# A change to a kernel

A Trainium2 kernel in raw Bass. Each change is traced through the code before it is run; then its result is given, and at the end why.

## The inputs

From the reference program:

~~~python
kernel_name = 'mk_gps_d2_gnn_r16_c71a63'
~~~

The reference program's inputs, by name, type and shape:

~~~text
x: float32 [625, 512]
src: int32 [20000]
dst: int32 [20000]
edge_weight: float32 [20000]
L0_gnn_weight: float32 [512, 512]
L0_mix_Wq: float32 [512, 512]
L0_mix_bq: float32 [512]
L0_mix_Wk: float32 [512, 512]
L0_mix_bk: float32 [512]
L0_mix_Wv: float32 [512, 512]
L0_mix_bv: float32 [512]
L0_mix_Wp: float32 [512, 512]
L0_mix_bp: float32 [512]
L0_ffn_ln1_g: float32 [512]
L0_ffn_ln1_b: float32 [512]
L0_ffn_Wq: float32 [512, 512]
L0_ffn_bq: float32 [512]
L0_ffn_Wk: float32 [512, 512]
L0_ffn_bk: float32 [512]
L0_ffn_Wv: float32 [512, 512]
L0_ffn_bv: float32 [512]
L0_ffn_Wo: float32 [512, 512]
L0_ffn_bo: float32 [512]
L0_ffn_gate_W: float32 [512, 8]
L0_ffn_gate_b: float32 [8]
L0_ffn_W1: float32 [8, 512, 2048]
L0_ffn_b1: float32 [8, 2048]
L0_ffn_W2: float32 [8, 2048, 512]
L0_ffn_b2: float32 [8, 512]
L1_gnn_Wq: float32 [2, 512, 512]
L1_gnn_bq: float32 [2, 512]
L1_gnn_Wk: float32 [2, 512, 512]
L1_gnn_Wv: float32 [2, 512, 512]
L1_gnn_Wo: float32 [2, 512, 512]
L1_gnn_bo: float32 [2, 512]
L1_gnn_W1: float32 [2, 128, 512]
L1_gnn_b1: float32 [2, 128]
L1_gnn_W2: float32 [2, 512, 128]
L1_gnn_b2: float32 [2, 512]
L1_gnn_g1: float32 [2, 512]
L1_gnn_beta1: float32 [2, 512]
L1_gnn_g2: float32 [2, 512]
L1_gnn_beta2: float32 [2, 512]
L1_gnn_ln_g: float32 [512]
L1_gnn_ln_b: float32 [512]
L1_mix_qkv_weight: float32 [1536, 512]
L1_mix_proj_weight: float32 [512, 512]
L1_mix_proj_bias: float32 [512]
L1_ffn_Wg: float32 [512, 8]
L1_ffn_W1: float32 [8, 512, 128]
L1_ffn_b1: float32 [8, 128]
L1_ffn_W2: float32 [8, 128, 512]
L1_ffn_b2: float32 [8, 512]
~~~

## The kernel

This version passes the check below. Parts that the changes do not touch are left out, as marked.

~~~python
from contextlib import ExitStack
import concourse.bass as bass
from concourse import mybir
F32 = mybir.dt.float32
BF16 = mybir.dt.bfloat16
FP16 = mybir.dt.float16
I32 = mybir.dt.int32
U32 = mybir.dt.uint32
F32R = mybir.dt.float32r
ALU = mybir.AluOpType
ACT = mybir.ActivationFunctionType
AX = mybir.AxisListType.X
N = 625
D = 512
P = 128
KC = D // P
NC = 5
NP = N // NC
EDGES = 20000
ET = EDGES // NP
GT = 6
KG = -(-ET // GT)
TP = ET + GT - 1
DW = 32
NW = -(-N // DW)
SW = N + 3
EX = 8
FF = 2048
FC = FF // P
TT = 64
MAXT = (N + EX * (TT - 1)) // TT
KT = -(-N // TT)
F1 = 128
HD = 64
PAIRS = D // (2 * HD)
ASCALE = HD ** -0.5
HALF = [(0, 312), (312, 313)]
PART = [(0, 2 * NP), (2 * NP, 3 * NP)]
WMIN = 64
SPLIT = [slice(0, 112), slice(112, NP)]
NO_EDGE = 1.0e30
EPS = 1e-5
COLS = {}
# ... lines 44 to 50 left out
NCOL = _n
ROWS = {n: i for i, n in enumerate(
    ["mix_bk", "mix_bv", "mix_bp", "ffn_bv", "ffn_bo", "ln1_g", "ln1_b", "ln_g", "ln_b", "proj_b"])}
RING = [("gnnW", "hp"), ("mixWq", "mq"), ("mixWk", "mk"), ("mixWv", "mv"), ("mixWp", "mM"), ("ffnWo", "ao"),
        ("gnnWo0", "wo0"), ("m1k", "nk"), ("m1q", "nq"), ("gnnWo1", "wo1"), ("m1v", "nv"), ("m1p", "nM")]
STAGES = {
# ... lines 57 to 64 left out
def staggered(product, turned):
    return [(product, 0), (product, 1), (product, 2), (turned, 0), (product, 3), (turned, 1), (product, 4),
            (turned, 2), (turned, 3), (turned, 4)]
ORDER = ["xnT0", "hp", "mq", "mk", "mv", "cntR", "mkv", "mks", "mM", "mz", "agg", staggered("mp", "yT"),
         6, staggered("ao", "tT"), "gate0", "rank", "last", "xnT1", 6, "wo0", "nk", "ffa0", "ffb0", "nq", "nks", "nz",
         6, "wo1", "nv", "nkv", "ffa1", "ffb1", "nM", [("np", 0)], "gN", [("np", c) for c in range(1, NC)], "zT", "gate1", "h1a", "pb", "h1b", "o1"]
UNIT = []
POS = {}
SLOT = {}
OWNER = {}
COUNT = {s: k for s, (k, _) in STAGES.items()}
# ... lines 76 to 86 left out
def bank_owner(stage, i):
    n = SLOT[stage, i] - 8
    while n >= 0 and n not in OWNER:
        n -= 8
    return OWNER[n] if n >= 0 else None
def freed_count(engine, unit):
    return sum(e == engine for e in UNIT[:unit + 1])
def build(nc, ins, out):
    ctx = ExitStack()
    with ctx:
        def sem(name):
            return ctx.enter_context(nc.semaphore(name))
        def sb(name, shape, dt=F32):
            return ctx.enter_context(nc.sbuf_tensor(name, shape, dt))
# ... lines 101 to 106 left out
        onesf = sb("onesf", [P, P])
# ... lines 108 to 115 left out
        small = sb("small", [P, 688])
# ... lines 117 to 119 left out
        AR = EW1_SIZE + 30893
        arena = sb("arena", [P, AR])
        def at(off, p, *dims):
            n = 1
            for d in dims:
                n *= d
            v = arena[0:p, off:off + n]
            if len(dims) == 2:
                return v.rearrange("p (a b) -> p a b", b=dims[1])
            if len(dims) == 3:
                return v.rearrange("p (a b c) -> p a b c", b=dims[1], c=dims[2])
            return v
# ... lines 132 to 137 left out
        T1, T2, T3 = [at(o_T + i * KC * N, P, KC, N) for i in range(3)]
        N1, N2, N3 = [at(o_N + i * NC * D, NP, NC, D) for i in range(3)]
        WT = at(o_N + 2 * NC * D, NP, NC, N)
# ... lines 141 to 196 left out
        PT = at(o_p, NP, 2 * NC, 2 * NP)
# ... lines 198 to 208 left out
        GN = at(o_A + 3600, NP, NC, D)
# ... lines 210 to 230 left out
        PB = take(P, 2, N)
        hb = take(P, 2, 4, 320)
        h1T = at(o_T + KC * N, P, EX, N)
        psum = ctx.enter_context(nc.psum_tensor("psum", [P, 8 * 512], F32))
        def bank(b, p, w, off=0):
            return psum[0:p, 512 * b + off:512 * b + off + w]
        xs_dram = nc.dram_tensor("token_rows", [(MAXT + 2) * TT, D], F32, kind="Internal").ap()
        ys_dram = nc.dram_tensor("expert_rows", [MAXT * TT, D], F32, kind="Internal").ap()
# ... lines 239 to 245 left out
        ln_var, ln_sd, ln_out = sem("ln_var"), sem("ln_sd"), sem("ln_out")
# ... lines 247 to 256 left out
        token_rows, x_biased = sem("token_rows"), sem("x_biased")
        diag_small = sem("diag_small")
        first_hot, iota_done, slot_wide, slot_turned, last_ready = (
            sem("first_hot"), sem("iota_done"), sem("slot_wide"), sem("slot_turned"), sem("last_ready"))
        x_gathered, y_scaled = sem("x_gathered"), sem("y_scaled")
        idx_ready, scale_5 = sem("idx_ready"), sem("scale_5")
        x_bp, y_bo = sem("x_bp"), sem("y_bo")
        mask_max, mask_ln, mask_out = sem("mask_max"), sem("mask_ln"), sem("mask_out")
        nbq_ready = sem("nbq_ready")
        A = []
# ... lines 267 to 273 left out
        M = {n: sem(f"moe_{n}") for n in (
# ... lines 275 to 281 left out
        def full(eng, stage, i):
            eng.wait_ge(unit_full, POS[stage, i % COUNT[stage]] + 1)
        def stage_out(eng, stage, upto=None):
            e = STAGES[stage][1]
            eng.wait_ge(freed_a if e == "a" else freed_v, freed_count(e, POS[stage, (upto or COUNT[stage]) - 1]))
        def unit_bank(stage, i):
            return SLOT[stage, i] % 8
        def out_sem(stage, i):
            return freed_a if STAGES[stage][1] == "a" else freed_v
# ... lines 291 to 294 left out
        def window_ranges(engine):
            _, values = nc.values_load_multi_w_load_instructions(bounds[0:1, 0:NW], engines=[engine], min_val=1,
                                                                 max_val=NW * KG * 16384 + 64 * ET + KG)
            return values
        def tile_range(eng, packed):
            return (eng.snap((packed >> 6) & 255, min_val=0, max_val=ET - 1), eng.snap(packed & 63, min_val=1, max_val=KG),
                    eng.snap(packed >> 14, min_val=0, max_val=(NW - 1) * KG))
        @block.sync
        def _(sp):
            sp.dma_start(srci, ins["src"]).then_inc(ld_edges, 16)
            sp.dma_start(dsti, ins["dst"]).then_inc(ld_edges, 16)
            sp.dma_start(wgt, ins["edge_w"]).then_inc(ld_edges, 16)
            for p in SPLIT:
# ... lines 308 to 317 left out
            def ring_load(n):
                full(sp, RING[n - 2][1], -1)
                sp.dma_start(ring[n % 2], ins[RING[n][0]]).then_inc(ld_ring[n % 2], 16)
            def attention_loads(a, name, between=lambda: None):
                s = A[a]
                def load(i):
                    if i:
                        sp.wait_ge(s["proj"], 6 * (i - 1) + 4)
                    sp.dma_start(aw[:, 0:1], ins[name][i][:, 0:1]).then_inc(s["wq"], 16)
                    sp.dma_start(aw[:, 1:2], ins[name][i][:, 1:2]).then_inc(s["wk"], 16)
                    if i:
                        sp.wait_ge(s["proj"], 6 * (i - 1) + 6)
                    sp.dma_start(aw[:, 2:3], ins[name][i][:, 2:3]).then_inc(s["wv"], 16)
# ... lines 331 to 342 left out
            def att0_between():
                ring_load(5)
            attention_loads(0, "att0", att0_between)
            def first_weights(buf, expert):
                sp.dma_start(EW1[buf], ins["moeW1"][expert]).then_inc(M[f"first{buf}"], 16)
            def second_weights(buf, expert):
                sp.dma_start(EW2[buf], ins["moeW2"][expert]).then_inc(M[f"second{buf}"], 16)
                for q in range(2):
                    sp.dma_start(eb2[buf][q * TT:(q + 1) * TT, :],
                                 ins["moe_b2"][expert, q * (D // 2):(q + 1) * (D // 2)].partition_broadcast(TT)
                                 ).then_inc(M[f"second{buf}"], 16)
# ... lines 354 to 371 left out
            def ff_loads(l):
                sp.dma_start(ffW1[:], ins[f"ffW1_{l}"]).then_inc(ld_ff, 16)
                sp.dma_start(ffW2[:], ins[f"ffW2_{l}"]).then_inc(ld_ff, 16)
            def later_loads():
                for n in range(6, 8):
                    ring_load(n)
                ff_loads(0)
                sp.wait_ge(ln_out, 4 * NC)
                sp.dma_start(l1W1, ins["l1W1"]).then_inc(l1w, 16)
                sp.dma_start(l1W2, ins["l1W2"]).then_inc(l1w, 16)
            attention_loads(1, "att1", later_loads)
            def later_loads_2():
                for n in range(8, 11):
                    ring_load(n)
                full(sp, "ffb0", -1)
                ff_loads(1)
# ... lines 388 to 396 left out
        def _(pool):
            def head_blocks(hd, ready, n):
                blocks = lambda t: t[:].rearrange("p (b d) -> p b d", d=hd)
                pool.affine_select(out=blocks(diag), in_=blocks(onesf), compare_op=ALU.is_gt, fill=0.0, base=1,
                                   pattern=[[-hd, P // hd], [0, hd]], channel_multiplier=1).then_inc(ready, 1)
                pool.wait_ge(ready, n)
                pool.affine_select(out=blocks(diag), in_=blocks(diag), compare_op=ALU.is_gt, fill=0.0, base=hd,
                                   pattern=[[hd, P // hd], [0, hd]], channel_multiplier=-1).then_inc(ready, 1)
            pool.memset(ident[:], 0.0).then_inc(consts, 1)
            pool.memset(onesf[:], 1.0).then_inc(consts, 1)
            pool.wait_ge(consts, 2)
            pool.affine_select(out=ident[:], in_=ident[:], compare_op=ALU.not_equal, fill=1.0, base=0,
# ... lines 409 to 411 left out
            pool.iota(iota_w[:, :], [[1, NW]], base=0, channel_multiplier=0,
                      allow_small_or_imprecise_dtypes=True).then_inc(consts, 1)
            pool.iota(iota_t[:, 0, :], [[1, ET]], base=1, channel_multiplier=0,
                      allow_small_or_imprecise_dtypes=True).then_inc(consts, 1)
            pool.iota(iota_t[:, 1, :], [[-1, ET]], base=ET, channel_multiplier=0,
                      allow_small_or_imprecise_dtypes=True).then_inc(consts, 1)
            pool.iota(iota_dst[:, :], [[1, DW]], base=0, channel_multiplier=0,
                      allow_small_or_imprecise_dtypes=True).then_inc(consts, 1)
            pool.iota(iota_src[:, :], [[1, SW + 1]], base=0, channel_multiplier=0,
                      allow_small_or_imprecise_dtypes=True).then_inc(consts, 1)
            pool.memset(zero_bf, 0.0).then_inc(consts, 1)
            pool.memset(small[:, 612:613], 1.0e-15)
# ... lines 424 to 429 left out
            for w in range(NW):
# ... lines 431 to 435 left out
                pool.tensor_tensor(WT[:, :, DW * w:DW * w + n], p3[:, :, 0, 0:n], p3[:, :, 2, 0:n],
                                   ALU.add).then_inc(wt_out, 1)
            pool.wait_ge(ln_out, NC)
            pool.wait_ge(ld_rows, 32)
            for c in range(NC):
                pool.tensor_tensor(xres[:, c, :], xres[:, c, :], row("mix_bp"), ALU.add).then_inc(x_bp, 1)
            pool.wait_ge(consts, 16)
            for t in range(MAXT + 2):
                pool.dma_start(xs_dram[t * TT:(t + 1) * TT, :], zero_rows_sb).then_inc(
                    zero_rows if t <= MAXT else M["st"], 16)
                if t < MAXT:
                    pool.dma_start(ys_dram[t * TT:(t + 1) * TT, :], zero_rows_sb).then_inc(zero_rows, 16)
            full(pool, "yT", -1)
            head_blocks(32, diag_small, 1)
            for c in range(NC):
                pool.tensor_tensor(N1[:, c, :], N1[:, c, :], row("ffn_bo"), ALU.add).then_inc(y_bo, 1)
            for c in range(NC):
                full(pool, "tT", c)
                pool.tensor_tensor(tokens[:, c, :], N3[:, c, :], row("ln1_g"), ALU.mult).then_inc(token_rows, 1)
                pool.wait_ge(token_rows, 2 * c + 1)
                pool.tensor_tensor(tokens[:, c, :], tokens[:, c, :], row("ln1_b"), ALU.add).then_inc(token_rows, 1)
            pool.iota(slot_iota, [[1, TT]], base=0, channel_multiplier=0,
                      allow_small_or_imprecise_dtypes=True).then_inc(iota_done, 1)
            for q in range(2):
                pool.wait_ge(iota_done, q + 1)
                pool.iota(small[q * TT:(q + 1) * TT, 613:614], [[0, 1]], base=0, channel_multiplier=1,
                          allow_small_or_imprecise_dtypes=True).then_inc(iota_done, 1)
            pool.wait_ge(token_rows, 2 * NC)
            pool.wait_ge(zero_rows, 16 * (2 * MAXT + 1))
            pool.wait_ge(M["st"], 16)
            pool.wait_ge(idx_ready, 1)
            for c in range(NC):
                pool.indirect_dma_start(
                    out=xs_dram, out_offset=bass.IndirectOffsetOnAxis(ap=idx[:, c:c + 1], axis=0),
                    in_=tokens[:, c, :], in_offset=None).then_inc(scattered, 16)
            pool.wait_ge(scattered, 16 * NC)
            pool.dma_start(xs, xs_dram[TT:2 * TT, :]).then_inc(M["xs"], 16)
            pool.wait_ge(slots_ready, 1)
            stored_tiles = pool.value_load(tiles[0:1, 2, 1:2], min_val=EX - 1, max_val=MAXT - 1)
            with pool.Fori(0, stored_tiles) as g:
# ... lines 476 to 489 left out
            for c in range(NC):
                pool.wait_ge(y_scaled, c + 1)
                pool.tensor_tensor(xres[:, c, :], yg[:, c, :], xres[:, c, :], ALU.add).then_inc(x_gathered, 1)
            pool.wait_ge(ln_out, 4 * NC)
            for n, name in enumerate(["ln_b", "proj_b"]):
                for c in range(NC):
# ... lines 496 to 499 left out
        def _(pe):
            def take_bank(stage, i):
                n = bank_owner(stage, i)
                if n is not None:
                    e = UNIT[n]
                    pe.wait_ge(freed_a if e == "a" else freed_v, freed_count(e, n))
                return unit_bank(stage, i)
            def turn_chunk(stage, src, c):
                b = take_bank(stage, c)
                for k in range(KC):
                    mm = pe.transpose(bank(b, P, NP, NP * k), src[:, c, k * P:(k + 1) * P], ident[0:NP, 0:NP])
                mm.then_inc(unit_full, 1)
            def rows_to_cols(stage, src, ready):
                for c in range(NC):
                    ready(c)
                    turn_chunk(stage, src, c)
            def ring_ready(n):
                pe.wait_ge(ld_ring[n % 2], 16 * (n // 2 + 1))
            def product_chunk(stage, srcT, w, c):
                b = take_bank(stage, c)
                for k in range(KC):
                    mm = pe.matmul(bank(b, NP, D), srcT[:, k, c * NP:(c + 1) * NP], w[:, k, :],
                                   start=(k == 0), stop=(k == KC - 1))
                mm.then_inc(unit_full, 1)
            def product_rows(stage, srcT, n):
                ring_ready(n)
                for c in range(NC):
                    product_chunk(stage, srcT, ring[n % 2], c)
            def product_cols(stage, srcT, n, also=lambda b: None):
                ring_ready(n)
                for m in range(KC):
                    for h, (o, w) in enumerate(HALF):
                        b = take_bank(stage, 2 * m + h)
                        also(b)
                        for k in range(KC):
                            mm = pe.matmul(bank(b, P, w), ring[n % 2][:, k, m * P:(m + 1) * P],
                                           srcT[:, k, o:o + w], start=(k == 0), stop=(k == KC - 1))
                        mm.then_inc(unit_full, 1)
# ... lines 538 to 547 left out
            pe.wait_ge(range_cols, 1)
            pe.matmul(bank(5, NW, WMIN), upper[0:NW, 0:NW], w_loops, start=True, stop=True).then_inc(range_cum, 1)
            rows_to_cols("xnT0", N1, lambda c: pe.wait_ge(ln_out, c + 1))
            stage_out(pe, "xnT0")
            pe.wait_ge(range_cols, 2)
            pe.matmul(bank(4, 1, WMIN), w_cols[:, 2:3], ident[0:NW, 0:WMIN],
                      start=True, stop=True).then_inc(range_rows, 1)
            product_rows("hp", T1, 0)
            pe.wait_ge(range_ready, 1)
            ranges = window_ranges(mybir.EngineType.PE)
            def window_banks(w):
                return 512 * (2 * (w % 4))
# ... lines 560 to 586 left out
            def window_out(b):
                w = NW - 4 + b // 2
                pe.wait_ge(parts_out, w + 1)
# ... lines 590 to 600 left out
            def key_values(stage, kr, vr):
                b = take_bank(stage, 0)
                for m in range(KC):
                    for c in range(NC):
                        mm = pe.matmul(bank(b, P, P, P * m), vr[:, c, m * P:(m + 1) * P], kr[:, c, m * P:(m + 1) * P],
                                       start=(c == 0), stop=(c == NC - 1))
                mm.then_inc(unit_full, 1)
            def key_sums(stage, kr):
                b = take_bank(stage, 0)
                for m in range(KC):
                    for c in range(NC):
                        mm = pe.matmul(bank(b, P, P, P * m), kr[:, c, m * P:(m + 1) * P], onesf[0:NP, :],
                                       start=(c == 0), stop=(c == NC - 1))
                mm.then_inc(unit_full, 1)
            def denominators(stage, qT):
                for m in range(KC):
                    for h, (o, w) in enumerate(HALF):
                        b = take_bank(stage, 2 * m + h)
                        pe.matmul(bank(b, P, w), k_blocks[:, m, :], qT[:, m, o:o + w],
                                  start=True, stop=True).then_inc(unit_full, 1)
            def folded_weights(stage, n):
                ring_ready(n)
                for m in range(KC):
                    b = take_bank(stage, m)
                    pe.matmul(bank(b, P, D), kv_blocks[:, m, :], ring[n % 2][:, m, :],
                              start=True, stop=True).then_inc(unit_full, 1)
            stage_out(pe, "mk")
            stage_out(pe, "mv")
# ... lines 629 to 644 left out
            def turned_when_normal(stage, src, n, c):
                pe.wait_ge(ln_out, n * NC + c + 1)
                turn_chunk(stage, src, c)
            for c in range(NC):
# ... lines 649 to 653 left out
            stage_out(pe, "yT")
            def attention(a, srcT, early):
                s = A[a]
                def projection(i, n):
# ... lines 658 to 714 left out
                def context(u):
                    i, c = divmod(u, NC)
                    pe.wait_ge(s["pTc"], 3 * u + 3)
                    if c == 0:
                        pe.wait_ge(s["vc"], 2 * i + 2)
                    for j in range(NC):
                        for h in range(2):
                            mm = pe.matmul(psum[h * HD:(h + 1) * HD, 5 * 512 + 256:5 * 512 + 256 + NP],
                                           vv[i % 2][:, j, h * HD:(h + 1) * HD],
                                           PT[:, u % 2 * NC + j, h * NP:(h + 1) * NP],
                                           start=(j == 0), stop=(j == NC - 1))
                    mm.then_inc(s["av"], 1)
# ... lines 727 to 748 left out
            def early_ao(c, ctx):
                if c == 0:
                    ring_ready(5)
                pe.wait_ge(ctx, (PAIRS - 1) * NC + c + 1)
                product_chunk("ao", T2, ring[5 % 2], c)
            attention(0, T1, early_ao)
            turned_when_normal("tT", N3, 2, 0)
            pe.wait_ge(A[0]["ctx"], PAIRS * NC)
            pe.wait_ge(ld_const, 16 * 5)
            def gate_chunk(b, srcT, W, c):
                for k in range(KC):
                    mm = pe.matmul(bank(b, NP, WMIN, WMIN * c), srcT[:, k, c * NP:(c + 1) * NP],
                                   W[:, k * EX:k * EX + WMIN], start=(k == 0), stop=(k == KC - 1))
                return mm
            product_chunk("ao", T2, ring[5 % 2], 3)
            turned_when_normal("tT", N3, 2, 1)
            gate_bank = take_bank("gate0", 0)
            stage_out(pe, "tT", 1)
            gate_chunk(gate_bank, T3, gateW, 0)
            product_chunk("ao", T2, ring[5 % 2], 4)
            for c in range(2, NC):
                turned_when_normal("tT", N3, 2, c)
                stage_out(pe, "tT", c)
                gate_chunk(gate_bank, T3, gateW, c - 1)
            stage_out(pe, "tT")
            gate_chunk(gate_bank, T3, gateW, NC - 1).then_inc(unit_full, 1)
            pe.wait_ge(gates_ready, 1)
            b = take_bank("rank", 0)
            onehot = small[0:NP, 640:688]
            pe.matmul(bank(b, NP, EX * (NC + 1)), upper[:], onehot, start=True, stop=False, skip_group_check=True)
            for d in range(1, NC + 1):
                mm = pe.matmul(bank(b, NP, EX * (NC + 1 - d), EX * d), onesf[0:NP, 0:NP],
                               onehot[:, 0:EX * (NC + 1 - d)], start=False, stop=(d == NC), skip_group_check=True)
            mm.then_inc(unit_full, 1)
            pe.wait_ge(first_hot, 1)
            for k4 in range(KC):
                for c in range(NC):
                    mm = pe.matmul(bank(5, P, TT, TT * k4), N3[:, c, k4 * P:(k4 + 1) * P], slot_hot[:, c, :],
                                   start=(c == 0), stop=(c == NC - 1))
            mm.then_inc(M["xsT"], 1)
            pe.wait_ge(slot_wide, 1)
            for c in range(NC):
                mm = pe.matmul(psum[:, 6 * 512 + (c // 4) * 512 + (c % 4) * NP:6 * 512 + (c // 4) * 512 + (c % 4 + 1) * NP],
                               slot_rows[:, c, :], ident[0:NP, 0:NP], start=True, stop=True)
            mm.then_inc(slot_turned, 1)
            pe.wait_ge(slots_ready, 1)
            pe.nop().then_inc(M["y"], 1)
            def tile_columns(n):
                pe.wait_ge(M["xs"], n * 16)
                pe.matmul(bank(5, P, TT), xs[:, 0:P], ident[0:TT, 0:TT], start=True, stop=True)
                for k4 in range(1, KC):
                    mm = pe.transpose(bank(5, P, TT, TT * k4), xs[:, k4 * P:(k4 + 1) * P], ident[0:TT, 0:TT])
                mm.then_inc(M["xsT"], 1)
# ... lines 802 to 839 left out
            for c in range(NC):
                for q in range(2):
                    b = take_bank("last", 2 * c + q)
                    pe.matmul(bank(b, NP, D // 2), last_hot[q * TT:(q + 1) * TT, c * NP:(c + 1) * NP],
                              ys[q * TT:(q + 1) * TT, :], start=True, stop=True).then_inc(unit_full, 1)
            rows_to_cols("xnT1", N2, lambda c: pe.wait_ge(ln_out, 3 * NC + c + 1))
            stage_out(pe, "xnT1")
            for l in range(2):
                def out_unit(n):
                    m, (o, w) = n % KC, PART[n // KC]
                    b = take_bank(f"wo{l}", n)
                    for k in range(KC):
                        mm = pe.matmul(bank(b, P, w), ring[(6 + 3 * l) % 2][:, k, m * P:(m + 1) * P], T3[:, k, o:o + w],
                                       start=(k == 0), stop=(k == KC - 1))
                    mm.then_inc(unit_full, 1)
                def early_out(n, ctx):
                    if n == 0:
                        ring_ready(6 + 3 * l)
                        pe.wait_ge(ctx, (PAIRS - 1) * NC + 2)
                    out_unit(n)
# ... lines 860 to 913 left out
            def hidden(stage, first):
                for n in range(COUNT[stage]):
                    f, h = divmod(first + n, 2)
                    o, w = HALF[h]
                    b = take_bank(stage, n)
                    for k in range(KC):
                        mm = pe.matmul(bank(b, P, w), l1W1[:, k, f * P:(f + 1) * P], T1[:, k, o:o + w],
                                       start=(k == 0), stop=(k == KC - 1))
                    mm.then_inc(unit_full, 1)
# ... lines 923 to 934 left out
            for c in range(NC):
                b = take_bank("o1", c)
                for f in range(EX):
                    if c == 0:
                        pe.wait_ge(h_out, 2 * f + 2)
                    pe.matmul(bank(b, NP, D), h1T[:, f, c * NP:(c + 1) * NP], l1W2[:, f, :], start=(f == 0), stop=False)
                pe.matmul(bank(b, NP, D), twos[:], b2rows[:], start=False, stop=True).then_inc(unit_full, 1)
        @block.scalar
        def _(act):
            def chunk_view(b):
                return bank(b, P, KC * NP).rearrange("p (k n) -> p k n", k=KC)
            def cols_out(stage, dst):
                for c in range(NC):
                    full(act, stage, c)
                    act.activation(dst[:, :, c * NP:(c + 1) * NP], chunk_view(unit_bank(stage, c)),
                                   ACT.Copy).then_inc(freed_a, 1)
            def rows_out(stage, dst, func=ACT.Copy):
                for c in range(NC):
                    full(act, stage, c)
                    act.activation(dst[:, c, :], bank(unit_bank(stage, c), NP, D), func).then_inc(freed_a, 1)
            def deviation(n):
                act.wait_ge(ln_var, NC * (n + 1))
                act.activation(small[0:NP, 40:45], small[0:NP, 30:35], ACT.Sqrt).then_inc(ln_sd, NC)
            def chunk_deviation(n, c):
                act.wait_ge(ln_var, NC * n + c + 1)
                act.activation(small[0:NP, 40 + c:41 + c], small[0:NP, 30 + c:31 + c], ACT.Sqrt).then_inc(ln_sd, 1)
            def chunk_cols_out(stage, dst, c):
                full(act, stage, c)
                act.activation(dst[:, :, c * NP:(c + 1) * NP], chunk_view(unit_bank(stage, c)),
                               ACT.Copy).then_inc(freed_a, 1)
# ... lines 965 to 975 left out
            def feature_exps(units):
                for n in units:
                    act.wait_ge(fm_min, n + 1)
                    p, w = (P, HALF[n % 2][1]) if n < 8 else (NP, D)
                    act.activation(fm[0:p, 1, 0:w], fm[0:p, 0, 0:w], ACT.Exp).then_inc(fm_exp, 1)
# ... lines 981 to 985 left out
            act.wait_ge(M["st"], 16)
            def folded_out(stage, dst):
                for m in range(KC):
                    full(act, stage, m)
                    act.activation(dst[:, m, :], bank(unit_bank(stage, m), P, D), ACT.Copy).then_inc(freed_a, 1)
            act.wait_ge(wt_out, NW)
            folded_out("mM", Mw[0])
# ... lines 993 to 996 left out
            chunk_cols_out("yT", T1, NC - 1)
            def attention(a, bk, early=lambda c: None):
                s = A[a]
                def projected(i, n):
                    act.wait_ge(s["proj"], 6 * i + n + 1)
                    o, w = HALF[n // 2]
                    src = bank(6 + n % 2, P, w)
                    if n in (0, 3):
                        act.activation(qt[i % 2][:, o:o + w], src, ACT.Identity, bias=nbq[:, i + a * KC:i + a * KC + 1],
                                       scale=-ASCALE).then_inc(s["qk"], 1)
                    elif bk:
                        act.activation(kt[i % 2][:, o:o + w], src, ACT.Identity, bias=col(bk, i)).then_inc(s["qk"], 1)
                    else:
                        act.activation(kt[i % 2][:, o:o + w], src, ACT.Copy).then_inc(s["qk"], 1)
                def exponentials(u):
                    for h in range(2):
                        act.wait_ge(s["max"], 2 * u + h + 1)
                        n = 2 * (u % 3) + h
                        act.activation(Sx[u % 3][h], Sx[u % 3][h], ACT.Exp, bias=small[0:NP, 80 + n:81 + n], scale=-1.0,
                                       accum_out=small[0:NP, 120 + n:121 + n]).then_inc(s["exp"], 1)
                def turned_out(u):
                    if u >= 2:
                        act.wait_ge(s["av"], u - 1)
                    for h in range(2):
                        act.wait_ge(s["pT"], 3 * u + h + 1)
                        act.activation(PT[:, u % 2 * NC:u % 2 * NC + 4, h * NP:(h + 1) * NP],
                                       bank(3 + h, NP, 4 * NP).rearrange("p (j n) -> p j n", j=4),
                                       ACT.Copy).then_inc(s["pTc"], 1)
                    act.wait_ge(s["pT"], 3 * u + 3)
                    act.activation(PT[:, u % 2 * NC + 4, :], bank(5, NP, 2 * NP), ACT.Copy).then_inc(s["pTc"], 1)
                act.activation(small[0:1, 95 + a:96 + a], onesf[0:1, 0:1], ACT.Exp)
                for n in range(4):
                    projected(0, n)
                exponentials(0)
                exponentials(1)
                for u in range(PAIRS * NC):
                    i, c = divmod(u, NC)
                    if u >= PAIRS * NC - 2:
                        early(u - (PAIRS * NC - 1))
                    if u:
                        turned_out(u - 1)
                    if u + 2 < PAIRS * NC:
                        exponentials(u + 2)
                    if i + 1 < PAIRS:
                        for n in ((0, 1), (2,), (3,), (), ())[c]:
                            projected(i + 1, n)
                early(1)
                turned_out(PAIRS * NC - 1)
            act.wait_ge(ld_const, 16 * 5)
            act.wait_ge(nbq_ready, 3)
            def early_deviation(c):
                if c < 0:
                    act.activation(small[0:1, 98:99], onesf[0:1, 0:1], ACT.Sqrt)
                else:
                    chunk_deviation(2, c)
            attention(0, "ffn_bk", early_deviation)
            def token_cols(c):
                full(act, "tT", c)
                for k in range(KC):
                    i_ = act.activation(T3[:, k, c * NP:(c + 1) * NP], bank(unit_bank("tT", c), P, NP, NP * k),
                                        ACT.Identity, bias=col("ln1_b", k), scale=col("ln1_g", k))
                i_.then_inc(freed_a, 1)
# ... lines 1059 to 1089 left out
            def batch_deviation(n):
                act.wait_ge(bn_var, n + 1)
                act.activation(small[:, 40:44], small[:, 30:34], ACT.Sqrt).then_inc(bn_sd, 1)
# ... lines 1093 to 1117 left out
            def scaled_rows(c):
                act.wait_ge(scale_5, c + 1)
                act.activation(N1[:, c, :], xres[:, c, :], ACT.Identity, bias=small[0:NP, 65 + c:66 + c],
                               scale=small[0:NP, 60 + c:61 + c]).then_inc(ln_out, 1)
            for c in range(NC):
                chunk_deviation(5, c)
# ... lines 1124 to 1151 left out
        def _(ve):
            done = [0]
            def link(ins_):
                done[0] += 1
                ins_.then_inc(dve, 1)
                ve.wait_ge(dve, done[0])
            def chunk_stats(src, c):
                return ve.bn_stats(small[0:NP, 6 * c:6 * c + 6], src[:, c, :])
            def norm_moments():
                for c in range(NC):
                    i_ = ve.bn_aggr(small[0:NP, 50 + 2 * c:52 + 2 * c], small[0:NP, 6 * c:6 * c + 6])
                link(i_)
                mv = small[0:NP, 50:60].rearrange("p (c t) -> p c t", t=2)
                ve.tensor_scalar(small[0:NP, 30:35], mv[:, :, 1], EPS, None, ALU.add).then_inc(ln_var, NC)
            def norm_scales(n):
                ve.wait_ge(ln_sd, NC * (n + 1))
                link(ve.reciprocal(small[0:NP, 60:65], small[0:NP, 40:45]))
            def chunk_moments(src, c):
                mv = small[0:NP, 50 + 2 * c:52 + 2 * c]
                link(chunk_stats(src, c))
                link(ve.bn_aggr(mv, small[0:NP, 6 * c:6 * c + 6]))
                ve.tensor_scalar(small[0:NP, 30 + c:31 + c], mv[:, 1:2], EPS, None, ALU.add).then_inc(ln_var, 1)
            def chunk_normal(n, src, dst, c):
                rstd = small[0:NP, 60 + c:61 + c]
                ve.wait_ge(ln_sd, NC * n + c + 1)
                link(ve.reciprocal(rstd, small[0:NP, 40 + c:41 + c]))
                ve.tensor_scalar(dst[:, c, :], src[:, c, :], small[0:NP, 50 + 2 * c:51 + 2 * c], rstd,
                                 ALU.subtract, ALU.mult).then_inc(ln_out, 1)
            def norm_apply(n, src, dst):
                mv = small[0:NP, 50:60].rearrange("p (c t) -> p c t", t=2)
                norm_scales(n)
                for c in range(NC):
                    i_ = ve.tensor_scalar(dst[:, c, :], src[:, c, :], mv[:, c, 0:1], small[0:NP, 60 + c:61 + c],
                                          ALU.subtract, ALU.mult)
                    i_.then_inc(ln_out, 1)
            def layer_norm(n, src, dst):
                norm_moments()
                norm_apply(n, src, dst)
# ... lines 1190 to 1282 left out
            def mask_count(c):
                full(ve, "cntR", 2 * c + 1)
                o = 512 * unit_bank("cntR", 2 * c) + 12
                ve.tensor_scalar(lnc[c % 2], psum[0:NP, o:o + N], 1.0, None, ALU.max).then_inc(mask_max, 1)
                ve.tensor_scalar(cnt_adj[:, c, :], psum[0:NP, o:o + N], 0.5, NO_EDGE, ALU.is_lt,
                                 ALU.mult).then_inc(freed_v, 2)
            mask_count(0)
            for c in range(NC):
                if c + 1 < NC:
                    mask_count(c + 1)
                ve.wait_ge(mask_ln, c + 1)
                ve.wait_ge(freed_v, freed_count("v", POS["cntR", 2 * c + 1]))
                ve.tensor_tensor(cnt_adj[:, c, :], cnt_adj[:, c, :], lnc[c % 2], ALU.subtract).then_inc(mask_out, 1)
                ve.wait_ge(mask_out, c + 1)
            def diagonal_blocks(stage, dst):
                full(ve, stage, 0)
                ve.tensor_tensor(dst, bank(unit_bank(stage, 0), P, KC * P).rearrange("p (m n) -> p m n", m=KC),
                                 diag[:].unsqueeze(1).to_broadcast([P, KC, P]), ALU.mult).then_inc(freed_v, 1)
            def add_chunk(stage, base, ready, n, total, dst, c):
                full(ve, stage, c)
                ve.wait_ge(ready, c + 1)
                ve.tensor_tensor(total[:, c, :], bank(unit_bank(stage, c), NP, D), base[:, c, :],
                                 ALU.add).then_inc(freed_v, 1)
                ve.wait_ge(freed_v, freed_count("v", POS[stage, c]))
                chunk_moments(total, c)
                if c:
                    chunk_normal(n, total, dst, c - 1)
                if c == NC - 1:
                    chunk_normal(n, total, dst, c)
            diagonal_blocks("mkv", kv_blocks)
            diagonal_blocks("mks", k_blocks)
            for n in range(8):
                m, h = divmod(n, 2)
                o, w = HALF[h]
                z = fm[:, n % 2, 0:w]
                full(ve, "mz", n)
                link(ve.reciprocal(z, bank(unit_bank("mz", n), P, w)))
                ve.tensor_tensor(T2[:, m, o:o + w], T2[:, m, o:o + w], z, ALU.mult).then_inc(freed_v, 1)
            for c in range(NC):
                full(ve, "agg", c)
                ve.wait_ge(x_bp, c + 1)
                i_ = ve.scalar_tensor_tensor(xres[:, c, :], bank(unit_bank("agg", c), NP, D), 0.0, xres[:, c, :],
                                             ALU.max, ALU.add)
                i_.then_inc(freed_v, 1)
            stage_out(ve, "agg")
            for c in range(NC):
                add_chunk("mp", xres, x_bp, 1, xres, N1, c)
            for a, name in enumerate(["ffn_bq", "bq0", "bq1"]):
                ve.tensor_scalar(nbq[:, a * KC:(a + 1) * KC], cols[:, COLS[name][0]:COLS[name][0] + KC], -ASCALE,
                                 None, ALU.mult).then_inc(nbq_ready, 1)
            def attention(a, bv, dst, early=lambda c: None):
                s = A[a]
                def values(i, n):
                    ve.wait_ge(s["proj"], 6 * i + n + 1)
                    c, w = (0, 3) if n == 4 else (3, 2)
                    src_ = bank(6 + n % 2, NP, P * w).rearrange("p (c d) -> p c d", d=P)
                    if bv:
                        b_ = rows[:, ROWS[bv], i * P:(i + 1) * P].unsqueeze(1).to_broadcast([NP, w, P])
                        ve.tensor_tensor(vv[i % 2][:, c:c + w, :], src_, b_, ALU.add).then_inc(s["vc"], 1)
                    else:
                        ve.tensor_copy(vv[i % 2][:, c:c + w, :], src_).then_inc(s["vc"], 1)
                def largest(u):
                    ve.wait_ge(s["score"], u + 1)
                    if u >= 3:
                        ve.wait_ge(s["pT"], 3 * (u - 2))
                    for h, o in ((0, 0), (1, 1536 - N)):
                        n = 2 * (u % 3) + h
                        mask = cnt_adj[:, u % NC, :] if a else zero_col.to_broadcast([NP, N])
                        ve.tensor_tensor_reduce(Sx[u % 3][h], psum[0:NP, o:o + N], mask, 1.0, NO_EDGE / 10, ALU.add,
                                                ALU.min, small[0:NP, 80 + n:81 + n]).then_inc(s["max"], 1)
                def scaled(u):
                    n = 2 * (u % 3)
                    total, inv = small[0:NP, 120 + n:122 + n], small[0:NP, 140 + n:142 + n]
                    ve.wait_ge(s["exp"], 2 * u + 2)
                    ve.tensor_scalar(total, total, 1.0e-16, None, ALU.add).then_inc(s["sum"], 1)
                    ve.wait_ge(s["sum"], 2 * u + 1)
                    ve.reciprocal(inv, total).then_inc(s["sum"], 1)
                    ve.wait_ge(s["sum"], 2 * u + 2)
                    for h in range(2):
                        ve.tensor_scalar(Sx[u % 3][h], Sx[u % 3][h], inv[:, h:h + 1], None,
                                         ALU.mult).then_inc(s["prob"], 1)
                def context_out(u):
                    i, c = divmod(u, NC)
                    ve.wait_ge(s["av"], u + 1)
                    ve.tensor_copy(dst[:, i, c * NP:(c + 1) * NP],
                                   psum[:, 5 * 512 + 256:5 * 512 + 256 + NP]).then_inc(s["ctx"], 1)
                largest(0)
                values(0, 4)
                largest(1)
                values(0, 5)
                scaled(0)
                for u in range(PAIRS * NC):
                    i, c = divmod(u, NC)
                    if u + 1 < PAIRS * NC:
                        scaled(u + 1)
                    if u + 2 < PAIRS * NC:
                        largest(u + 2)
                    if i + 1 < PAIRS and c >= 3:
                        values(i + 1, c + 1)
                    if u >= PAIRS * NC - 2:
                        early(u - (PAIRS * NC - 2))
                    if u:
                        context_out(u - 1)
                early(2)
                context_out(PAIRS * NC - 1)
            attention(0, "ffn_bv", T2, lambda c: add_chunk("ao", N1, y_bo, 2, N2, N3, c))
            for c in (3, 4):
                add_chunk("ao", N1, y_bo, 2, N2, N3, c)
            lg = small[0:NP, 160:200].rearrange("p (c e) -> p c e", e=EX)
            ex = small[0:NP, 240:280].rearrange("p (c e) -> p c e", e=EX)
            one = small[0:NP, 640:680].rearrange("p (c e) -> p c e", e=EX)
            tmp = small[0:NP, 280:320].rearrange("p (c e) -> p c e", e=EX)
            mx = small[0:NP, 320:325]
            sm = small[0:NP, 325:330]
            gw = small[0:NP, 330:335]
            v5 = small[0:NP, 335:340]
            bc = lambda x: x.unsqueeze(2).to_broadcast([NP, NC, EX])
            def exp_gates(stage, n, bias):
                full(ve, stage, 0)
                v = bank(unit_bank(stage, 0), NP, NC * WMIN).rearrange("p (c e) -> p c e", e=WMIN)[:, :, 0:EX]
                if bias:
                    i_ = ve.tensor_tensor(lg, v, gate_b[:].unsqueeze(1).to_broadcast([NP, NC, EX]), ALU.add)
                else:
                    i_ = ve.tensor_copy(lg, v)
                i_.then_inc(freed_v, 1)
                ve.wait_ge(freed_v, freed_count("v", POS[stage, 0]))
                link(ve.tensor_reduce(mx, lg, AX, ALU.max))
                ve.tensor_tensor(lg, lg, bc(mx), ALU.subtract).then_inc(gl_in, 1)
                ve.wait_ge(gl_out, n)
                link(ve.tensor_reduce(sm, ex, AX, ALU.add))
            exp_gates("gate0", 1, True)
            link(ve.reciprocal(gw, sm))
            e8 = small[0:NP, 340:348]
            for e in range(EX):
                i_ = ve.memset(e8[:, e:e + 1], float(EX - e))
            i_ = ve.memset(small[0:NP, 680:688], 0.0)
            link(i_)
            link(ve.tensor_reduce(v5, ex, AX, ALU.max))
            link(ve.tensor_tensor(tmp, ex, bc(v5), ALU.is_equal))
            link(ve.tensor_tensor(tmp, tmp, e8.unsqueeze(1).to_broadcast([NP, NC, EX]), ALU.mult))
            link(ve.tensor_reduce(v5, tmp, AX, ALU.max))
            ve.tensor_tensor(one, e8.unsqueeze(1).to_broadcast([NP, NC, EX]), bc(v5), ALU.is_equal).then_inc(gates_ready, 1)
            steps = small[0:NP, 500:500 + KT]
            over = small[0:NP, 512:512 + EX * KT].rearrange("p (e k) -> p e k", k=KT)
            for k in range(KT):
                i_ = ve.memset(steps[:, k:k + 1], k * TT + 0.5 if k else -1.0)
            link(i_)
            full(ve, "rank", 0)
            b = unit_bank("rank", 0)
            nt = small[0:NP, 350:358]
            ft = small[0:NP, 360:368]
            cnt_e = small[0:NP, 370:378]
            big = small[0:NP, 378:386]
            link(ve.tensor_copy(cnt_e, bank(b, NP, EX, EX * NC)))
            link(ve.tensor_tensor(over, cnt_e.unsqueeze(2).to_broadcast([NP, EX, KT]),
                                  steps.unsqueeze(1).to_broadcast([NP, EX, KT]), ALU.is_gt))
            link(ve.tensor_reduce(nt, over, AX, ALU.add))
            sums_ = [nt, small[0:NP, 388:396], small[0:NP, 396:404], small[0:NP, 404:412]]
            for p in range(3):
# ... lines 1442 to 1446 left out
            ve.tensor_tensor(tmp, bank(b, NP, NC * EX).rearrange("p (c e) -> p c e", e=EX),
                             big.unsqueeze(1).to_broadcast([NP, NC, EX]), ALU.add).then_inc(freed_v, 1)
            ve.wait_ge(freed_v, freed_count("v", POS["rank", 0]))
            link(ve.tensor_tensor(tmp, tmp, one, ALU.mult))
            link(ve.tensor_reduce(v5, tmp, AX, ALU.add))
            ve.tensor_copy(idx[:], v5).then_inc(idx_ready, 1)
            ve.wait_ge(iota_done, 3)
            ve.tensor_tensor(slot_hot, slot_iota.unsqueeze(1).to_broadcast([NP, NC, TT]),
                             v5.unsqueeze(2).to_broadcast([NP, NC, TT]), ALU.is_equal).then_inc(first_hot, 1)
# ... lines 1456 to 1474 left out
            def tile_columns(n):
                ve.wait_ge(M["xsT"], n + 1)
                ve.tensor_copy(xsT.rearrange("p a b -> p (a b)"), bank(5, P, KC * TT)).then_inc(M["xsTv"], 1)
# ... lines 1478 to 1502 left out
            def batch_norm(n, g, beta):
# ... lines 1504 to 1522 left out
                ve.wait_ge(bn_out, 4 * (n + 1))
            def add_cols(stage, base, bias, parts, also=lambda n: None):
                for n in range(8):
                    if parts is PART:
                        m, (o, w) = n % KC, PART[n // KC]
                    else:
                        m, (o, w) = n // 2, HALF[n % 2]
                    full(ve, stage, n)
                    ve.scalar_tensor_tensor(T2[:, m, o:o + w], bank(unit_bank(stage, n), P, w), col(bias, m),
                                            base[:, m, o:o + w], ALU.add, ALU.add).then_inc(freed_v, 1)
                    also(n)
                ve.wait_ge(freed_v, freed_count("v", POS[stage, 7]))
            def divide_queries(n):
                m, (o, w) = n // 2, HALF[n % 2]
                stage_out(ve, "nz", n + 1)
                link(ve.reciprocal(Zs[:, m, o:o + w], Zs[:, m, o:o + w]))
                i_ = ve.tensor_tensor(Q2[:, m, o:o + w], Q2[:, m, o:o + w], Zs[:, m, o:o + w], ALU.mult)
                if n == 7:
                    link(i_)
# ... lines 1542 to 1554 left out
            def add_product(c):
                full(ve, "np", c)
                ve.tensor_tensor(xres[:, c, :], bank(unit_bank("np", c), NP, D), xres[:, c, :], ALU.add).then_inc(freed_v, 1)
                ve.wait_ge(freed_v, freed_count("v", POS["np", c]))
# ... lines 1559 to 1572 left out
            link(i_)
            ve.nop().then_inc(ln_out, NC)
            def row_scales(c):
                rstd = small[0:NP, 60 + c:61 + c]
                ve.wait_ge(ln_sd, NC * 5 + c + 1)
                link(ve.reciprocal(rstd, small[0:NP, 40 + c:41 + c]))
                ve.scalar_tensor_tensor(small[0:NP, 65 + c:66 + c], small[0:NP, 50 + 2 * c:51 + 2 * c], -1.0, rstd,
                                        ALU.mult, ALU.mult).then_inc(scale_5, 1)
# ... lines 1581 to 1600 left out
            def expert_sum(n):
                f, h = divmod(n, 2)
                o, w = HALF[h]
                ve.wait_ge(h_g, 2 * n + 2)
                ve.tensor_tensor(h1T[:, f, o:o + w], hb[:, n % 2, 2, 0:w], hb[:, n % 2, 3, 0:w], ALU.add).then_inc(h_out, 1)
# ... lines 1606 to 1622 left out
def kernel(**inputs):
# ... lines 1624 to 1627 left out
    def as_rows(x):
        return x.reshape(NC, NP, D).transpose(1, 0, 2)
    def edges(x):
        return x.reshape(ET, NP).T
    def weight(w):
        return w.reshape(w.shape[0] // P, P, w.shape[1]).transpose(1, 0, 2)
    def pair_weights(q, k, v):
        w = np.stack([q, k, v]).reshape(3, KC, P, PAIRS, P)
        return w.transpose(3, 2, 0, 1, 4)
# ... lines 1637 to 1667 left out
    ins = {k[3:]: nc.dram_tensor(k, v.shape, mybir.dt.from_np(v.dtype), kind="ExternalInput").ap()
           for k, v in arrays.items()}
    out = nc.dram_tensor("out_rows", [NP, NC, D], F32, kind="ExternalOutput").ap()
# ... lines 1671 to 1674 left out
~~~

## The check

Each version is built for the chip and then run in the instruction-level simulator with its race detector on. The run must end, and the outputs must be finite and agree with the reference within bounds. A version can fail by a data race, a semaphore race, a deadlock, NaN or inf, wrong values, a read of memory that it has not written, or a refusal by the build. The simulator fills memory that was never written with NaN and refuses most reads of bytes that still belong to an earlier tile.

## Change 1, to the kernel above

~~~diff
--- before.py
+++ after.py
@@ -449,17 +449,22 @@
             head_blocks(32, diag_small, 1)
             for c in range(NC):
                 pool.tensor_tensor(N1[:, c, :], N1[:, c, :], row("ffn_bo"), ALU.add).then_inc(y_bo, 1)
-            for c in range(NC):
-                full(pool, "tT", c)
+            def token_chunk(c):
                 pool.tensor_tensor(tokens[:, c, :], N3[:, c, :], row("ln1_g"), ALU.mult).then_inc(token_rows, 1)
                 pool.wait_ge(token_rows, 2 * c + 1)
                 pool.tensor_tensor(tokens[:, c, :], tokens[:, c, :], row("ln1_b"), ALU.add).then_inc(token_rows, 1)
+            for c in range(2):
+                full(pool, "tT", c)
+                token_chunk(c)
             pool.iota(slot_iota, [[1, TT]], base=0, channel_multiplier=0,
                       allow_small_or_imprecise_dtypes=True).then_inc(iota_done, 1)
             for q in range(2):
                 pool.wait_ge(iota_done, q + 1)
                 pool.iota(small[q * TT:(q + 1) * TT, 613:614], [[0, 1]], base=0, channel_multiplier=1,
                           allow_small_or_imprecise_dtypes=True).then_inc(iota_done, 1)
+            pool.wait_ge(ln_out, 3 * NC)
+            for c in range(2, NC):
+                token_chunk(c)
             pool.wait_ge(token_rows, 2 * NC)
             pool.wait_ge(zero_rows, 16 * (2 * MAXT + 1))
             pool.wait_ge(M["st"], 16)
@@ -760,26 +765,33 @@
                     mm = pe.matmul(bank(b, NP, WMIN, WMIN * c), srcT[:, k, c * NP:(c + 1) * NP],
                                    W[:, k * EX:k * EX + WMIN], start=(k == 0), stop=(k == KC - 1))
                 return mm
+            def keep_busy(b, n):
+                for _ in range(n):
+                    pe.matmul(bank(b, P, P), onesf[:], onesf[:], start=True, stop=True)
             product_chunk("ao", T2, ring[5 % 2], 3)
             turned_when_normal("tT", N3, 2, 1)
             gate_bank = take_bank("gate0", 0)
             stage_out(pe, "tT", 1)
             gate_chunk(gate_bank, T3, gateW, 0)
             product_chunk("ao", T2, ring[5 % 2], 4)
+            b = take_bank("rank", 0)
             for c in range(2, NC):
                 turned_when_normal("tT", N3, 2, c)
                 stage_out(pe, "tT", c)
                 gate_chunk(gate_bank, T3, gateW, c - 1)
+                if c == 2:
+                    keep_busy(b, 4)
             stage_out(pe, "tT")
             gate_chunk(gate_bank, T3, gateW, NC - 1).then_inc(unit_full, 1)
+            keep_busy(b, 10)
             pe.wait_ge(gates_ready, 1)
-            b = take_bank("rank", 0)
             onehot = small[0:NP, 640:688]
             pe.matmul(bank(b, NP, EX * (NC + 1)), upper[:], onehot, start=True, stop=False, skip_group_check=True)
             for d in range(1, NC + 1):
                 mm = pe.matmul(bank(b, NP, EX * (NC + 1 - d), EX * d), onesf[0:NP, 0:NP],
                                onehot[:, 0:EX * (NC + 1 - d)], start=False, stop=(d == NC), skip_group_check=True)
             mm.then_inc(unit_full, 1)
+            keep_busy(gate_bank, 13)
             pe.wait_ge(first_hot, 1)
             for k4 in range(KC):
                 for c in range(NC):
@@ -1298,14 +1310,14 @@
                 full(ve, stage, 0)
                 ve.tensor_tensor(dst, bank(unit_bank(stage, 0), P, KC * P).rearrange("p (m n) -> p m n", m=KC),
                                  diag[:].unsqueeze(1).to_broadcast([P, KC, P]), ALU.mult).then_inc(freed_v, 1)
-            def add_chunk(stage, base, ready, n, total, dst, c):
+            def add_chunk(stage, base, ready, n, total, dst, c, normal=True):
                 full(ve, stage, c)
                 ve.wait_ge(ready, c + 1)
                 ve.tensor_tensor(total[:, c, :], bank(unit_bank(stage, c), NP, D), base[:, c, :],
                                  ALU.add).then_inc(freed_v, 1)
                 ve.wait_ge(freed_v, freed_count("v", POS[stage, c]))
                 chunk_moments(total, c)
-                if c:
+                if c and normal:
                     chunk_normal(n, total, dst, c - 1)
                 if c == NC - 1:
                     chunk_normal(n, total, dst, c)
@@ -1330,7 +1342,7 @@
             for a, name in enumerate(["ffn_bq", "bq0", "bq1"]):
                 ve.tensor_scalar(nbq[:, a * KC:(a + 1) * KC], cols[:, COLS[name][0]:COLS[name][0] + KC], -ASCALE,
                                  None, ALU.mult).then_inc(nbq_ready, 1)
-            def attention(a, bv, dst, early=lambda c: None):
+            def attention(a, bv, dst, early=lambda c: None, closing=lambda: None):
                 s = A[a]
                 def values(i, n):
                     ve.wait_ge(s["proj"], 6 * i + n + 1)
@@ -1385,7 +1397,9 @@
                         context_out(u - 1)
                 early(2)
                 context_out(PAIRS * NC - 1)
-            attention(0, "ffn_bv", T2, lambda c: add_chunk("ao", N1, y_bo, 2, N2, N3, c))
+                closing()
+            attention(0, "ffn_bv", T2, lambda c: add_chunk("ao", N1, y_bo, 2, N2, N3, c, c < 2),
+                      lambda: chunk_normal(2, N2, N3, 1))
             for c in (3, 4):
                 add_chunk("ao", N1, y_bo, 2, N2, N3, c)
             lg = small[0:NP, 160:200].rearrange("p (c e) -> p c e", e=EX)
@@ -1410,23 +1424,22 @@
                 ve.tensor_tensor(lg, lg, bc(mx), ALU.subtract).then_inc(gl_in, 1)
                 ve.wait_ge(gl_out, n)
                 link(ve.tensor_reduce(sm, ex, AX, ALU.add))
-            exp_gates("gate0", 1, True)
-            link(ve.reciprocal(gw, sm))
             e8 = small[0:NP, 340:348]
+            steps = small[0:NP, 500:500 + KT]
+            over = small[0:NP, 512:512 + EX * KT].rearrange("p (e k) -> p e k", k=KT)
             for e in range(EX):
                 i_ = ve.memset(e8[:, e:e + 1], float(EX - e))
+            for k in range(KT):
+                i_ = ve.memset(steps[:, k:k + 1], k * TT + 0.5 if k else -1.0)
             i_ = ve.memset(small[0:NP, 680:688], 0.0)
             link(i_)
+            exp_gates("gate0", 1, True)
             link(ve.tensor_reduce(v5, ex, AX, ALU.max))
             link(ve.tensor_tensor(tmp, ex, bc(v5), ALU.is_equal))
             link(ve.tensor_tensor(tmp, tmp, e8.unsqueeze(1).to_broadcast([NP, NC, EX]), ALU.mult))
             link(ve.tensor_reduce(v5, tmp, AX, ALU.max))
             ve.tensor_tensor(one, e8.unsqueeze(1).to_broadcast([NP, NC, EX]), bc(v5), ALU.is_equal).then_inc(gates_ready, 1)
-            steps = small[0:NP, 500:500 + KT]
-            over = small[0:NP, 512:512 + EX * KT].rearrange("p (e k) -> p e k", k=KT)
-            for k in range(KT):
-                i_ = ve.memset(steps[:, k:k + 1], k * TT + 0.5 if k else -1.0)
-            link(i_)
+            link(ve.reciprocal(gw, sm))
             full(ve, "rank", 0)
             b = unit_bank("rank", 0)
             nt = small[0:NP, 350:358]
~~~

### Trace

1. Hunks.
- Pool: `token_chunk` split; chunks 0,1 behind `full(pool, "tT", c)`; chunks 2..4 move after the iotas, behind `ln_out >= 15`. Touches `tokens`, `N3`, `token_rows`, `iota_done`.
- PE: `keep_busy` writes ones matmuls, 128x128, into a bank; `take_bank("rank", 0)` moves up; 4 + 10 matmuls into the rank bank, 13 into `gate_bank`.
- DVE: `add_chunk` gains `normal`.
- DVE: `attention` gains `closing`.
- DVE: `chunk_normal(2, N2, N3, 1)` moves after `context_out(19)`. Touches `ln_sd`, `ln_out`.
- DVE: memsets of `e8`, `steps`, `small[:, 680:688]` move before `exp_gates`; `reciprocal(gw, sm)` moves after the `gates_ready` instruction.

2. Pool reads of `N3`. `ln_out` counts: two earlier norms give 10, then `chunk_normal(2, ..., c)` adds one for each chunk, matching `pe.wait_ge(ln_out, n * NC + c + 1)` with n = 2: 11..15. `pool.wait_ge(ln_out, 3 * NC)` therefore follows all five writes of `N3`. `token_rows`: chunk 0 waits 1, chunk 2 waits 5, chunk 4 waits 9, total 10 = `2 * NC`. The chunk order is kept and the counts hold.

3. Does dropping `full(pool, "tT", c)` lose another order? The wait on 15 follows DVE's `add_chunk("ao", ..., 4)`, which read `N1[:, 4]` and waited `y_bo`. The iotas now follow only `tT` chunk 1. The definitions of `tokens` and `slot_iota` are left out, so aliases cannot be traced. `small[:, 613:614]` is disjoint from columns 612 and 640:688. Can the wait on 15 hang? DVE needs `y_bo` (already posted by Pool) and PE's `ao` units, which need nothing later from Pool.

4. DVE norm order. Before: early(0) at u=18, early(1) at u=19 (normal 0), early(2) (normal 1), `context_out(19)`. After: early(2) has `normal` false, then `context_out(19)`, then normal 1. c=3 gives normal 2; c=4 gives normal 3 and 4. Each chunk is normalised once, `ln_out` 11..15 in order. Normal 1 waits `ln_sd >= 12`, from ACT's `early(1)`, which needs `ln_var` of chunk 1, posted at u=19. PE waits `ctx >= 20` after turning chunk 0, and `context_out(19)` now comes sooner. Statistic columns are per chunk (50+2c, 40+c, 60+c), so chunk 2's moments leave chunk 1's intact. This hunk is sound.

5. Bank numbers. Let `mp`0 take slot s. The staggered list fills s..s+9, and 6 is an integer entry whose handling (lines 76 to 86) is left out. Relative to `ao`0 at slot t: ao0 t, ao1 t+1, ao2 t+2, tT0 t+3, ao3 t+4, tT1 t+5, ao4 t+6, tT2 t+7, tT3 t+8, tT4 t+9, gate0 t+10, rank t+11. With consecutive slots the gate bank's prior owner is slot t+2 (ao2) and the rank bank's is t+3 (tT0). The passing code takes `gate_bank` right after tT1, which agrees with an owner issued earlier. If the integer aligns t to bank 6, gate is bank 0 and rank is bank 1; that alignment is not printed.

6. Moved `take_bank("rank", 0)`. It waits `freed_a` for tT0. PE has already passed `stage_out(pe, "tT", 1)`, the same count, so the wait is met at once and cannot hang. tT0's four ACT reads end with `i_.then_inc(freed_a, 1)` on the last. `keep_busy(b, 4)` and `keep_busy(b, 10)` thus write a released bank that no other engine touches until `full(ve, "rank", 0)`. The loop's `turn_chunk` has its own local `b`.

7. Accumulation in the rank bank. The dummy matmuls leave 128.0 in columns 0:128. The first real matmul has `start=True` and overwrites columns 0:48 on 125 partitions; d = 1..5 add onto columns 8d..48, all set by it. The Trainium skill, "PSUM — Partial Sum Buffer", states that MATMULs start and complete in program order, so the dummies land first. DVE reads columns 40:48 and 0:40 only. Values are unaffected.

8. Does `keep_busy(gate_bank, 13)` collide with DVE's read of the logits? The read in `exp_gates` increments `freed_v`, DVE waits on it with `ve.wait_ge(freed_v, freed_count("v", POS[stage, 0]))`, and later `one` increments `gates_ready`. PE passes `pe.wait_ge(gates_ready, 1)` before the rank matmuls and the dummies. The read is ordered ahead of the writes.

9. The next user of the gate bank. These 13 matmuls carry no increment. Slot t+18 is `last`6, written by PE in program order and read after `unit_full`. DVE meanwhile reads the rank bank, t+11, a different bank. The following PE writes go to banks 5, 6, 7; later readers there wait `xsT` or `slot_turned`, posted by later matmuls that complete after the dummies. The expert loop (lines 802 to 839) is left out; its PE writes follow in order. Any ACT or DVE access to that bank must wait on a later matmul. No printed line breaks this.

10. Operand legality. `onesf` is [128,128] fp32 in SBUF, written by Pool's memset and already read by PE in `key_sums` and the rank matmuls. The output is 128 fp32 columns of one bank, each a closed group with start and stop. The gate group for chunk 1 is closed before the dummies, which target another bank.

11. Moved memsets. `e8` is 340:348, `steps` 500:510 (KT = 10), and 680:688. `over` is 512:592, `lg` 160:200, `v5` 335:340: no overlap. They follow `chunk_normal` of chunk 4, which touches columns 58, 64 and `N3`. One `link` on the last memset remains. The Trainium skill, "PSUM — Partial Sum Buffer", gives the VectorE queue as strict FIFO, and many linked instructions stand between the memsets and their reads. Is an earlier reader of 500:510 uncovered? Printed attention code uses 80..146. No earlier printed line uses 500:510.

12. Removed `link`s and the moved reciprocal. `sm` is written by a linked reduce. `reciprocal(gw, sm)` stays linked and reads `sm`, writes 330:335. The instruction before it writes `one` (640:680), disjoint. `gw` has no printed reader before the new place; later readers are left out and followed `gates_ready` or later DVE signals. The later `tensor_tensor(tmp, tmp, one)` reads `one`, whose write increments only `gates_ready`; DVE's `full(ve, "rank", 0)` follows PE's wait on it. The later write of `tmp` follows a linked reduce that read it. The link count `done` falls by one on both sides together.

13. Weighing. No deadlock, count error or unwritten read follows from the printed lines. The riskiest new access is `keep_busy(gate_bank, 13)`, closed by `pe.wait_ge(gates_ready, 1)` behind DVE's `freed_v` wait. Next come the earlier iotas and the slot map, both resting partly on left-out lines, where a data race would be the likeliest fault. The forecast is a pass.

Verdict before the run: it passes the check (chance of passing: 82 in 100).

### Result

The version failed with a data race.

~~~text
RaceCondition: Serialization hazard (Pool instruction with Q7 core 0 writing SBUF partitions 64-79 then Pool instruction with Q7 core 4 writing SBUF partitions 64-79): the earlier instruction is Pool instruction #117 and engine Pool is only synchronized with Pool instructions through #116 when the current instruction issues; two Q7 cores both reading, or both writing, the same 16 SBUF partitions at the same time can corrupt data and hang the Pool engine (seen on trn2 hardware). Make the Pool engine wait for the earlier instruction's completion before it issues the current one.
Earlier instruction:
I-444 :  PL Iota wait:S[iota_done]>=2 out=[dt.float32@small_set+44645:[[688, 64], [1, 1]]] pattern=[[0, 1]] base=0 channel_multiplier=1  update:S[iota_done]++1
Current instruction:
I-446 :  PL TensorTensor wait:S[ln_out]>=15 out=[dt.float32@arena_set+28492:[[39085, 125], [1, 512]]] in=[dt.float32@arena_set+25932:[[39085, 125], [1, 512]], dt.float32@rows_set+2560:[[5120, 125], [1, 512]]] op=AluOpType.mult  update:S[token_rows]++1
~~~

## Trying a fix

The message names instruction #117, I-444, the `pool.iota` for q = 1. It waits `iota_done` >= 2 and writes 64 partitions of `small`, starting at 64, so its Q7 core 0 writes 64-79. The current instruction, I-446, is the multiply of `token_chunk(2)`, on 125 partitions from 0, whose core 4 writes 64-79. Its wait, `ln_out` >= 15, counts DVE work. Pool is synchronized only through #116, which fits the q = 0 iota. Moving chunks 2 to 4 behind the iotas set it off; before, no printed compute instruction followed q = 1 directly. The repair must wait for that iota's completion. `iota_done` gets one from `slot_iota` and one from each q, so 3 covers it. A wait before the loop serves all three chunks. The two iotas already wait 1 and 2.

~~~diff
--- before.py
+++ after.py
@@ -463,4 +463,5 @@
                 pool.iota(small[q * TT:(q + 1) * TT, 613:614], [[0, 1]], base=0, channel_multiplier=1,
                           allow_small_or_imprecise_dtypes=True).then_inc(iota_done, 1)
+            pool.wait_ge(iota_done, 3)
             pool.wait_ge(ln_out, 3 * NC)
             for c in range(2, NC):
~~~

Pool cannot issue `token_chunk(2)` until the q = 1 iota has completed, so cores 0 and 4 no longer meet on partitions 64-79. The count 3 is reached by Pool instructions already issued, so the wait cannot hang, and it adds no increment. No storage changes. What remains is a fault hidden so far: an alias of `tokens` or `slot_iota`, or the matmuls of `keep_busy` against a left-out reader. That risk is small. Chance of passing: 87 in 100.

The patched version passed the check.

The run passed, so the check finds Pool ordered behind the last iota; the version was not run on a chip. The patch cures the fault, because the wait is for that iota's own completion. It gives up only the overlap of that iota with the multiply of `token_chunk(2)` and keeps every part of the change. No hunk of the change was tested alone, and the printed lines show no other place to mend.

## Why change 1 failed

Consecutive Pool instructions are no barrier between Q7 cores, as the Trainium skill, "GPSIMD Engine Reference", states. The message adds the rule for one group of 16 partitions, with corruption or a hang seen on trn2; whether the cores meet depends on timing. Before the change, waits and DMAs followed the iota, and the next printed `pool.tensor_tensor` waited on `y_scaled`, likely posted after `ve.wait_ge(iota_done, 3)`.

The trace in hindsight. Step 3 visited the place and closed it on addresses: "`small[:, 613:614]` is disjoint from columns 612 and 640:688." It checked what the iotas now follow, not what now follows the last iota. No step asked whether two Pool instructions with disjoint bytes can still need a wait between them.

The printed loop hinted otherwise. `pool.wait_ge(iota_done, q + 1)` separates the `q = 0` and `q = 1` iotas, which write different partitions and share no data. Step 2 tied `ln_out >= 15` to DVE's writes of `N3`, and that count says nothing of the iota.

Step 13 listed the iotas as a lesser risk and put it down partly to left-out lines, although the deciding lines are printed. Its riskiest access, `keep_busy(gate_bank, 13)`, is unchanged in the patched version, which passed.

To carry over. When a change brings two Pool compute instructions together, count each one's Q7 cores from the start partition of its operand. Where different cores would both read, or both write, the same 16 partitions, check that Pool waits for the earlier instruction's completion before it issues the later one. Disjoint bytes and a wait on another engine's semaphore did not satisfy the check here.
